# A change to a kernel

A Trainium2 kernel in raw Bass. Each change is traced through the code before it is run; then its result is given, and at the end why.

## The inputs

From the reference program:

~~~python
kernel_name = 'mk_gnn_preln_d2_gnn_r16_14cde9'
~~~

The reference program's inputs, by name, type and shape:

~~~text
x: float32 [3125, 256]
src: int32 [103125]
dst: int32 [103125]
edge_type_16: int32 [103125]
L0_gnn_W1: float32 [256, 256]
L0_gnn_b1: float32 [256]
L0_gnn_W2: float32 [256, 256]
L0_gnn_b2: float32 [256]
L0_gnn_W3: float32 [256, 256]
L0_gnn_b3: float32 [256]
L1_gnn_relvectors: float32 [16, 256]
L1_gnn_w_ih: float32 [768, 256]
L1_gnn_w_hh: float32 [768, 256]
L1_gnn_b_ih: float32 [768]
L1_gnn_b_hh: float32 [768]
~~~

## The kernel

This version passes the check below. Parts that the changes do not touch are left out, as marked.

~~~python
from contextlib import ExitStack
import concourse.bass as bass
from concourse import mybir
ALU = mybir.AluOpType
ACT = mybir.ActivationFunctionType
AX_X = mybir.AxisListType.X
F32, F16, I32 = mybir.dt.float32, mybir.dt.float16, mybir.dt.int32
RMAX = bass.bass_isa.ReduceOp.max
P = 128
EPS = 1e-5
BANK = 512
QUARTERS = 4
SUPER = QUARTERS * P
WINDOW = 20
# ... lines 15 to 23 left out
REL_BANK, OUT_BANK = 4, 5
# ... lines 25 to 31 left out
LOADS = 4
BLOCK = 32
# ... lines 34 to 42 left out
def program(nc, x, src, dst, rel, convs, relvec, w_ih_t, w_hh_t, b_ih, b_hh, x1_dram, table_dram, mixed_dram, out):
    N, D = x.shape
    E = src.shape[0]
    R = relvec.shape[0]
    T = -(-N // P)
    TAIL = N - (T - 1) * P
    NS = -(-E // SUPER)
    Q = -(-NS // P)
# ... lines 51 to 55 left out
    CW = (N + WINDOW) // 2 * 2
    HALVES = D // P
    G = 3 * D
    CHUNK = BANK
    NC = -(-N // CHUNK)
# ... lines 61 to 66 left out
    SP, PE, DVE, ACTE, POOL = nc.sync, nc.tensor, nc.vector, nc.scalar, nc.gpsimd
    def rows(t):
        return P if t < T - 1 else TAIL
    with ExitStack() as ctx:
# ... lines 71 to 74 left out
        count = sb("count", [P, T, CW], F16)
# ... lines 76 to 79 left out
        bias = [params[:, (2 * HALVES + i) * D:(2 * HALVES + i + 1) * D] for i in range(3)]
        agg = sb("agg", [P, HALVES, CHUNK], F32)
        pair_a = sb("pair_a", [P, 8, P], F32)
        work, scaled = ([pair_a[:, 4 * i + 2 * k:4 * i + 2 * k + 2, :].rearrange("p a d -> p (a d)") for k in range(2)] for i in range(2))
        xt = [sb(f"xt{i}", [P, D], F32) for i in range(2)]
# ... lines 85 to 96 left out
        scales = sb("scales", [P, 8], F32)
# ... lines 98 to 100 left out
        ps = ctx.enter_context(nc.psum_tensor("ps", [P, 8, BANK], F32))
# ... lines 102 to 149 left out
        COUNT_ROWS = 32 + WINDOW
# ... lines 151 to 157 left out
        def piece(of, n, dt=F16):
# ... lines 159 to 175 left out
        SQUARE = GROUP * WINDOW
# ... lines 177 to 185 left out
        rel_rows = slice(REL_ROW, REL_ROW + R)
        chapter_counts = [node_a[rel_rows, T - 1, a, 0:CHAPTER * SQUARE].rearrange("p (g b k) -> p g b k", b=GROUP, k=WINDOW) for a in range(2)]
        NEAR, FAR = 3, 4
# ... lines 189 to 194 left out
        STAGE_AT = NEAR * SIZE
        far_stage = flat_b[:, STAGE_AT:STAGE_AT + FAR * 2 * P].rearrange("p (c a d) -> p c a d", c=FAR, a=2)
        PAIR_B_AT = STAGE_AT + FAR * 2 * P
        pair_b = flat_b[:, PAIR_B_AT:PAIR_B_AT + 2 * 8 * P].bitcast(F32).rearrange("p (a d) -> p a d", a=8)
# ... lines 199 to 216 stand in the diff
        pads_set = sem("pads_set")
        starts_in, nexts_in, src_in, dst_in, types_in, asked_in = (
            sem(n) for n in ("starts_in", "nexts_in", "src_in", "dst_in", "types_in", "asked_in"))
        limits_set, firsts_negated, words_made, words_turned, offsets_made = (sem(n) for n in (
# ... lines 221 to 263 left out
        def load_rows(engine, row, of, got):
            engine.dma_start(row[:, 0:Q - 1, :], of[0:whole * SUPER].rearrange("(q p e) -> p q e", p=P, e=SUPER)).then_inc(got, 16)
            engine.wait_ge(pads_set, PADS)
            for r0, r1 in ((0, rest // 16 * 16), (rest // 16 * 16, rest)):
                engine.dma_start(row[r0:r1, Q - 1, :], of[(whole + r0) * SUPER:(whole + r1) * SUPER].rearrange("(p e) -> p e", e=SUPER)).then_inc(got, 16)
            engine.dma_start(row[rest:rest + 1, Q - 1, 0:LEFT], of[FULL * SUPER:E].rearrange("(p e) -> p e", p=1)).then_inc(got, 16)
        def prepare_sp():
# ... lines 271 to 278 left out
            SP.dma_start(h1[0:TAIL, T - 1, :], x[(T - 1) * P:N, :]).then_inc(x_in[XG], 16)
        def load_params_sp():
            for i in range(2):
                SP.dma_start(weight[i], convs[i][0].rearrange("(f p) d -> p f d", p=P)).then_inc(w_in[i], 16)
            for i in range(3):
                SP.dma_start(bias[i], spread(convs[i][1])).then_inc(biases_in, 16)
# ... lines 285 to 321 left out
        def prepare_dve():
# ... lines 323 to 384 left out
            last = slice(SUPER - P, SUPER)
# ... lines 386 to 460 left out
        def prepare_pe():
            PE.wait_ge(ident16_made, 1)
            for bank, (row, ready, n) in enumerate(((low_r, rows_cast, 1), (rank_r, rows_cast, 1 + Q), (rel_r, rows_cast, 2 + Q),
# ... lines 464 to 466 left out
                for j in range(row.shape[2] // P):
                    for q in range(Q):
                        last = PE.transpose(quarter_bank[:, j, q * P:(q + 1) * P], row[:, q, j * P:(j + 1) * P], ident16[:, :])
                last.then_inc(rows_turned, 1)
            PE.wait_ge(words_made, 1)
            for q in range(Q):
                last = PE.matmul(ps[0:1, 6, q * P:(q + 1) * P], offset_word[:, q:q + 1], ident[:, :], start=(q == 0), stop=(q == Q - 1),
                                 skip_group_check=True)
            last.then_inc(words_turned, 1)
# ... lines 476 to 528 left out
            "h_made", "h_turned", "h_out", "rz_done", "nh_done", "nh_read", "n_done", "biased", "gates", "shared", "n_sum", "new_n", "z_used", "result"))
        h_in, h_stored = [sem(f"h_in{k}") for k in range(2)], [sem(f"h_stored{k}") for k in range(2)]
        state_turned, w_scaled = sem("state_turned"), sem("w_scaled")
        h_blocks = [bias[0], bias[1]]
        h_dram = table_dram.rearrange("n d -> (n d)")
# ... lines 534 to 552 stand in the diff
        def gru_begin_sp(order):
            for i in range(AHEAD):
                gru_load_sp(order, i)
        def gru_weights_sp():
            for of, rz, n in ((w_ih_t, w_ih_rz, w_ih_n), (w_hh_t, w_hh_rz, w_hh_n)):
                halves = of.rearrange("(f p) g -> p f g", p=P)
                SP.dma_start(rz, halves[:, :, 0:2 * D]).then_inc(gru_w_in, 16)
# ... lines 560 to 565 stand in the diff
            t, slot = order[i], i % AHEAD
            if stored and i + 2 < T:
                SP.wait_ge(nh_done, i + 1)
                state_load_sp(order, i + 2)
            SP.wait_ge(result, i + 1)
            SP.dma_start(out[t * P:t * P + rows(t), :], h_tile[slot][0:rows(t), :]).then_inc(out_done[slot], 16)
            if i + AHEAD < T:
                gru_load_sp(order, i + AHEAD)
# ... lines 574 to 592 left out
        def gru_tile_act(order, i, stored):
# ... lines 594 to 601 left out
            ACTE.activation(gate_rz[k][0:m, :], gate_rz[k][0:m, :], ACT.Sigmoid).then_inc(gates, 1)
# ... lines 603 to 605 left out
            ACTE.activation(new_share[k][0:m, :], gate_rz[k][0:m, D:2 * D], ACT.Copy, scale=-1.0, bias=1.0).then_inc(shared, 1)
# ... lines 607 to 610 left out
        def gru_turn_pe(order, i):
# ... lines 612 to 615 left out
            for f in range(HALVES):
                turned = PE.transpose(ps[:, H_BANK, f * P:f * P + m], h_tile[i % AHEAD][0:m, f * P:(f + 1) * P], ident[0:m, 0:m])
            turned.then_inc(h_turned, 1)
        def gru_tile_pe(order, i, sums, stored):
# ... lines 620 to 625 left out
                PE.wait_ge(n_sum, i - 1)
            rz, ni = RZ_BANK[k], ps[:, NI_BANK, 0:D]
            hs = [h_t[k][:, f, 0:m] for f in range(HALVES)]
            for f in range(HALVES):
# ... lines 630 to 636 stand in the diff
                done = PE.matmul(ps[0:m, rz, 0:2 * D], hs[f], w_hh_rz[:, f, :], start=False, stop=(f == HALVES - 1))
            done.then_inc(rz_done, 1)
            if i:
                PE.wait_ge(nh_read, i)
            for f in range(HALVES):
                done = PE.matmul(ps[0:m, NH_BANK, 0:D], hs[f], w_hh_n[:, f, :], start=(f == 0), stop=(f == HALVES - 1))
# ... lines 643 to 645 left out
            for f in range(HALVES):
                done = PE.matmul(ni[0:m, :], sums[f], w_ih_n[:, f, :], start=(f == 0), stop=(f == HALVES - 1))
# ... lines 648 to 650 left out
        def gru_tile_dve(order, i):
# ... lines 652 to 654 left out
            if i == 0:
                DVE.wait_ge(gru_b_in, 64)
                DVE.tensor_tensor(bias_rz, bias_rz, bias_rz2, ALU.add).then_inc(*dve_seq.up())
# ... lines 658 to 661 left out
            DVE.tensor_tensor(rz_gate[0:m, :], ps[0:m, rz, :], bias_rz[0:m, :], ALU.add).then_inc(biased, 1)
            DVE.wait_ge(nh_done, i + 1)
            DVE.tensor_tensor(v, ps[0:m, NH_BANK, 0:D], bias_hn[0:m, :], ALU.add).then_inc(nh_read, 1)
# ... lines 665 to 668 left out
            DVE.tensor_tensor(v, v, bias_in[0:m, :], ALU.add).then_inc(*dve_seq.up())
# ... lines 670 to 674 left out
            DVE.tensor_tensor(h, h, x1_tile[slot][0:m, :], ALU.add).then_inc(*dve_seq.up())
            DVE.wait_ge(new_n, i + 1)
            DVE.wait_ge(shared, i + 1)
            DVE.tensor_tensor(v, v, new_share[k][0:m, :], ALU.mult).then_inc(*dve_seq.up())
            DVE.wait_ge(*dve_seq.now)
            DVE.tensor_tensor(h, h, v, ALU.add).then_inc(result, 1)
        for engine in (SP, PE, DVE, ACTE, POOL):
# ... lines 682 to 700 left out
        sums_done, sums_out, conv_done, conv_read, node_scaled, node_high, node_ready = (sem(n) for n in (
# ... lines 702 to 704 left out
        first_summed, product_done, last_done, rest_done, rest_out, first_out, block_out, step_made = (sem(n) for n in (
            "first_summed", "product_done", "last_done", "rest_done", "rest_out", "first_out", "block_out", "step_made"))
# ... lines 707 to 712 left out
        chunks = [0, NC - 1, *range(1, NC - 1)]
        tiles_of = {c: list(range(c * CHUNK // P, min((c + 1) * CHUNK // P, T))) for c in range(NC)}
        order = [t for c in chunks for t in tiles_of[c]]
        place = {t: i for i, t in enumerate(order)}
        done_before = [sum(len(tiles_of[c]) for c in chunks[:i]) for i in range(NC + 1)]
# ... lines 718 to 757 left out
        RANKS = ps[0:COUNT_ROWS, 5, 0:EACH // 2].rearrange("p (j s) -> p j s", j=2)
        CNT, HIST = ps[:, 5, 0:WINDOW * Q], ps[:, 5, WINDOW * Q:WINDOW * Q + T]
# ... lines 760 to 762 left out
        COLUMNS = ps[:, 7, :].rearrange("p (i d) -> p i d", i=2)
# ... lines 764 to 780 left out
        def build_pe():
            PE.wait_ge(keys_out, 5)
            for s in range(NS):
                k, i = s // BATCH % PAIRS_KEPT, s % 2
                due = early_products[products_after[s - 1] if s else 0:products_after[s]]
                between = due if s + 1 < NS else []
# ... lines 787 to 818 left out
        def relations_pe(g):
            if g:
                PE.wait_ge(rel_out, g)
            for j in range(QUARTERS):
                last = PE.matmul(ps[0:SQUARE, REL_BANK, 0:SQUARE], group_rows(g, j).rearrange("p m k i -> p (m k i)"),
# ... lines 824 to 826 left out
        def beside_pe(beat):
            if beat < WINDOW:
                PE.wait_ge(ranks_ready, beat + 2)
                ranks = rank_is[beat].rearrange("p (j s) -> p j s", j=QUARTERS)
                for h in range(2):
                    row = 32 * h + beat
                    last = PE.matmul(RANKS, picks[:, COUNT_ROWS - 1 - row:2 * COUNT_ROWS - 1 - row], ranks[:, 2 * h:2 * h + 2, :],
# ... lines 834 to 836 left out
            if beat == COUNTS_AT:
                PE.wait_ge(counts_out, 1)
                for q in range(Q):
                    for j in range(2):
                        last = PE.matmul(CNT[0:lanes(q), q * WINDOW:(q + 1) * WINDOW], counts_t[0:COUNT_ROWS, j, q * P:q * P + lanes(q)],
# ... lines 842 to 844 left out
            if 0 <= t < T:
# ... lines 846 to 851 left out
                for f in range(HALVES):
                    last = PE.transpose(turned(t)[:, f, 0:m], h1[0:m, t, f * P:(f + 1) * P], ident[0:m, 0:m])
                last.then_inc(x_turned, 1)
            t = beat - WEIGH_AT
            if 0 <= t < T:
# ... lines 857 to 863 left out
                for f in range(HALVES):
                    last = PE.matmul(weighed(t)[0:m, :], turned_x(t)[:, f, 0:m], w_early[0][:, f, :], start=(f == 0), stop=(f == HALVES - 1))
                last.then_inc(x_weighted, 1)
            if beat == HIST_AT:
                PE.wait_ge(hist_due, 2)
                for w in range(WINDOW):
                    for q in range(Q):
                        part, pair = divmod(w, WINDOW // 2)
                        last = PE.matmul(HIST, low_of[q][part][0:lanes(q), pair // 2, :, pair % 2],
# ... lines 873 to 875 left out
            if beat == COLUMNS_AT:
                PE.wait_ge(abs_made, 2)
                for i in range(2):
                    for f in range(HALVES):
                        last = PE.matmul(COLUMNS[:, i, :], xt[0][:, 0:P], agg[:, i, f * D:(f + 1) * D], start=(f == 0), stop=(f == HALVES - 1),
                                         skip_group_check=True)
                last.then_inc(abs_summed, 1)
        def early_product_pe(u, t):
# ... lines 884 to 891 left out
            last = PE.matmul(out_slot(u)[0:m, :], count[:, t, u * P:u * P + m], node_a[:, t, :, :].rearrange("p a d -> p (a d)"),
# ... lines 893 to 1057 left out
        def build_act():
# ... lines 1059 to 1061 left out
            for s in range(NS):
# ... lines 1063 to 1067 left out
                to = count[:, :, bass.ds(start_of[s % LOADS], WINDOW)]
# ... lines 1069 to 1171 left out
        H_LAYER = HALVES * NC
# ... lines 1173 to 1182 left out
        def sums_pe(h, nodes, c, f, tail_rows, sources, first, last, ready_at, between):
            cols = min(CHUNK, N - c * CHUNK)
# ... lines 1185 to 1212 left out
        def conv_pe(j, i, t, at_col, sums):
# ... lines 1214 to 1218 left out
            done.then_inc(conv_done, 1)
# ... lines 1220 to 1223 left out
        def layers_pe():
            PE.wait_ge(win_written, NS)
            PE.wait_ge(chunk_looped, 1)
            for u in range(EARLY, T):
                m = rows(u)
                PE.wait_ge(conv_read, u - OUT_SLOTS + 1)
                for t in range(T):
                    last = PE.matmul(out_slot(u)[0:m, :], count[:, t, u * P:u * P + m], node_a[:, t, :, :].rearrange("p a d -> p (a d)"),
                                     start=(t == 0), stop=(t == T - 1))
                last.then_inc(conv_done, 1)
            def last_convs(layer):
                def between(n):
                    if n == CONVS_AT:
                        convs_pe(layer, (layer - 1) * H_LAYER, NC - 1)
                return between
            for layer, nodes in ((1, node_b), (2, node_a)):
                h0 = (layer - 1) * H_LAYER
                tail_rows = REL_ROW if layer == 1 else DOUBLED
                for i, c in enumerate(chunks):
# ... lines 1243 to 1245 left out
                    for f in range(HALVES):
# ... lines 1247 to 1249 left out
                        if f == 0 and i:
                            convs_pe(layer, h0, i - 1)
# ... lines 1252 to 1257 left out
        def convs_pe(layer, h0, i):
            c = chunks[i]
            PE.wait_ge(sums_out, h0 + HALVES * (i + 1))
            PE.wait_ge(w_in[layer], 16)
            for t in tiles_of[c]:
                conv_pe(layer * T + place[t], layer, t, t * P - c * CHUNK, agg)
# ... lines 1264 to 1270 stand in the diff
        def columns_of(p, half):
            return slice(p * FREED + half * CHUNK, p * FREED + (half + 1) * CHUNK)
        def block(p, half, odd):
            return count[:, odd:T - 1:2, columns_of(p, half)]
        T1, B11, B21, B22, T2, T3, T4 = range(NEAR + FAR)
        OF_BLOCK = {T1: (1, 0), B11: (0, 0), B21: (0, 1), B22: (0, 1), T2: (1, 0), T3: (1, 0), T4: (1, 1)}
        PRODUCTS = [(T1, B11, B21, T4, T2, B22, T3), (B11, T1, B21, T2, B22, T4, T3)]
        BLOCKS_OUT = ("t1", "c11", "t2", "c12", "t3", "c21", "c22")
        STEPS = ("s2", "s4", "s3")
        def product_at(p, which):
            if which == "last":
                return last_done, p + 1
            return product_done, 7 * p + PRODUCTS[p > 0].index(which) + 1
        def block_out_at(p, which):
            return block_out, 7 * p + BLOCKS_OUT.index(which) + 1
        def step_at(p, which):
            return step_made, 3 * p + STEPS.index(which) + 1
# ... lines 1288 to 1309 left out
        def rest_pe():
            cols = slice((T - 1) * P, N)
            for f, whole in enumerate(((B11, B21), (B11, T1, B22))):
                to = ps[:, 4, f * P:f * P + TAIL]
# ... lines 1314 to 1326 left out
        def last_tail_pe(p):
            PE.wait_ge(*block_out_at(p, "t3"))
            tail_pe(p, T3, 1, 1).then_inc(last_done, 1)
        def paired_sums_first_pe(p):
# ... lines 1331 to 1352 left out
            PE.wait_ge(far_in[B22 - NEAR], 16)
            rest_pe()
            PE.wait_ge(far_in[T2 - NEAR], 16)
            PE.wait_ge(*step_at(p, "s2"))
            product_pe(p, T2, range(PAIRED), True, nothing).then_inc(product_done, 1)
            PE.wait_ge(*block_out_at(p, "t1"))
            PE.wait_ge(*step_at(p, "s4"))
            product_pe(p, B22, range(PAIRED), False, nothing)
            tail_pe(p, B22, 1, 0).then_inc(product_done, 1)
            PE.wait_ge(far_in[T3 - NEAR], 16)
            PE.wait_ge(*block_out_at(p, "t2"))
            PE.wait_ge(*step_at(p, "s3"))
            product_pe(p, T3, range(PAIRED), False, nothing).then_inc(product_done, 1)
        def paired_sums_next_pe(p):
            n, every = gru_before(p - 1), range(PAIRED)
            if p > 1:
                PE.wait_ge(*block_out_at(p - 1, "c21"))
            product_pe(p, B11, every, True, nothing).then_inc(product_done, 1)
            if p == 1:
                last_tail_pe(0)
            PE.wait_ge(*block_out_at(p - 1, "c12"))
            product_pe(p, T1, every, True, nothing).then_inc(product_done, 1)
            PE.wait_ge(*block_out_at(p - 1, "c11"))
# ... lines 1376 to 1383 stand in the diff
            PE.wait_ge(*block_out_at(p, "t1"))
            PE.wait_ge(*step_at(p, "s4"))
            product_pe(p, B22, every, False, nothing)
            tail_pe(p, B22, 1, 0).then_inc(product_done, 1)
# ... lines 1388 to 1394 left out
            PE.wait_ge(*block_out_at(p, "t2"))
            PE.wait_ge(*step_at(p, "s3"))
            product_pe(p, T3, every, False, nothing).then_inc(product_done, 1)
# ... lines 1398 to 1401 left out
        def gru_pe(n):
# ... lines 1403 to 1407 left out
            else:
                PE.wait_ge(*block_out_at(p, "c22" if half else "c12"))
# ... lines 1410 to 1417 left out
        def step_dve(p, which):
            to, of, after = {"s2": (block(p, 1, 0), block(p, 0, 0), T1), "s4": (block(p, 0, 1), block(p, 1, 0), B21),
                             "s3": (block(p, 1, 0), block(p, 1, 1), T2)}[which]
            DVE.wait_ge(*product_at(p, after))
            DVE.wait_ge(first_summed, p + 1)
            if which != "s2":
                DVE.wait_ge(*step_at(p, STEPS[STEPS.index(which) - 1]))
            DVE.tensor_tensor(to, to, of, ALU.subtract).then_inc(step_made, 1)
        def block_dve(p, which):
            blocks_of = block_sums[p % 2]
            to, of, plus, after = {"t1": (BLOCK_22, T1, first_sum, T1), "c11": (BLOCK_11, B21, first_sum, B21),
# ... lines 1429 to 1431 left out
            DVE.wait_ge(*product_at(p, after))
            DVE.wait_ge(first_out, p + 1)
            if which in ("c12", "c21", "c22"):
                DVE.wait_ge(*block_out_at(p, {"c12": "t2", "c21": "t3", "c22": "t1"}[which]))
            DVE.scalar_tensor_tensor(out=blocks_of[to], in0=ps[:, bank_of(p, of), :], scalar=scales[:, 5:6], in1=plus,
                                     op0=ALU.mult, op1=ALU.add).then_inc(block_out, 1)
        def node_factor_dve(i):
            DVE.tensor_scalar(dscale[:, :], dinv[:, :], scales[:, i:i + 1], None, ALU.mult).then_inc(*dve_seq.up())
            DVE.wait_ge(*dve_seq.now)
        def relu_tiles_dve(layer, tiles, first, nodes_next):
            for n, t in enumerate([*tiles, None]):
                if n:
                    before, j = tiles[n - 1], first + n - 1
                    mb, kb = rows(before), before % 2
                if t is not None:
                    m, k = rows(t), t % 2
                    DVE.wait_ge(conv_done, first + n + 1)
                    if first + n >= 2:
                        DVE.wait_ge(node_scaled, first + n - 1)
                    DVE.scalar_tensor_tensor(out=work[k][0:m, :], in0=ps[0:m, 4 + (first + n) % 4, 0:D], scalar=dinv[0:m, t:t + 1],
                                             in1=bias[layer][0:m, :], op0=ALU.mult, op1=ALU.add).then_inc(conv_read, 1)
# ... lines 1453 to 1462 left out
        def layers_dve():
# ... lines 1464 to 1475 left out
            relation = slice(REL_ROW, REL_ROW + R)
            DVE.wait_ge(conv_done, 2 * T)
            DVE.memset(node_b[:, T - 1, :, :], 0.0).then_inc(rel_cleared, 1)
            DVE.wait_ge(rel_high, 1)
            DVE.scalar_tensor_tensor(out=node_b[relation, T - 1, 1, :], in0=xt[0][relation, :], scalar=scales[relation, 2:3],
                                     in1=node_b[relation, T - 1, 0, :], op0=ALU.mult, op1=ALU.subtract).then_inc(rel_table, 1)
            for i, c in enumerate(chunks):
                if i + 1 < NC:
                    loops_dve(i, c)
                norm_dve(i, c)
            last = tiles_of[chunks[-1]]
            step_dve(0, "s2")
# ... lines 1488 to 1504 stand in the diff
                step_dve(p, "s2")
                block_dve(p, "t1")
                block_dve(p, "c11")
                step_dve(p, "s4")
                gru_tile_dve(gru_order, n)
                block_dve(p, "t2")
                step_dve(p, "s3")
                gru_tile_dve(gru_order, n + 1)
                block_dve(p, "c12")
                for g in range(n + 2, n + 6):
                    gru_tile_dve(gru_order, g)
# ... lines 1516 to 1523 left out
        def loops_dve(i, c):
            DVE.wait_ge(sums_done, H_LAYER + HALVES * (i + 1))
            loops(ALU.subtract, tiles_of[c][0], tiles_of[c][-1] + 1).then_inc(chunk_looped, 1)
# ... lines 1527 to 1529 left out
        def state_dve(t):
            n, m = place[t], blocks(t) * BLOCK
            if n >= 2:
                DVE.wait_ge(*stores_of(order, n - 2))
            for f in range(HALVES):
                done = DVE.transpose(h_blocks[n % 2][0:m, f * P:(f + 1) * P], shaped_tile(t)[0:m, f, :])
            done.then_inc(state_turned, 1)
# ... lines 1537 to 1540 left out
        def pair_mix_dve(i):
            pair = pairs[i % 2]
            DVE.wait_ge(x1_shaped, place[2 * i + 1] + 1)
# ... lines 1544 to 1548 left out
        def pair_low_dve(i):
            pair, to = pairs[i % 2], far_of(i)
# ... lines 1551 to 1553 left out
            DVE.tensor_tensor(to[:, :, 1, :], pair[:, NEAR:NEAR + FAR, :], to[:, :, 0, :], ALU.subtract).then_inc(pair_ready, 1)
        def far_of(i):
            return far_stage if i < EARLY_PAIRS else far[:, :, i, :, :]
        def norm_dve(nth, c):
            tiles = tiles_of[c]
            cols = slice(tiles[0], tiles[-1] + 1)
            for t in tiles:
# ... lines 1561 to 1563 left out
                DVE.wait_ge(conv_done, j + 1)
# ... lines 1565 to 1567 left out
                DVE.scalar_tensor_tensor(out=work[k][0:m, :], in0=ps[0:m, 4 + j % 4, 0:D], scalar=dinv[0:m, t:t + 1],
                                         in1=bias[2][0:m, :], op0=ALU.mult, op1=ALU.add).then_inc(conv_read, 1)
# ... lines 1570 to 1577 left out
            DVE.tensor_scalar(newt[:, 3, cols], moments[:, cols, 1], EPS, None, ALU.add).then_inc(*root_due.up())
# ... lines 1579 to 1582 left out
            DVE.tensor_scalar(newt[:, 0, cols], rstd[:, cols], scales[:, 2:3], None, ALU.mult).then_inc(*dve_seq.up())
            DVE.tensor_scalar(newt[:, 1, cols], negmr[:, cols], scales[:, 2:3], None, ALU.mult).then_inc(norm_ready, 1)
            if c == NC - 1:
                m = rows(T - 1)
                DVE.wait_ge(node_high, 2 * T + 1)
                DVE.tensor_tensor(node_b[0:m, T - 1, 1, :], scaled[0][0:m, :], node_b[0:m, T - 1, 0, :], ALU.subtract).then_inc(node_ready, 1)
                state_dve(T - 1)
                return
            of = [t // 2 for t in tiles[::2]]
# ... lines 1592 to 1598 left out
        def node_high_act(j, t, nodes_next):
            m, k = rows(t), t % 2
            ACTE.wait_ge(node_scaled, j + 1)
            ACTE.activation(nodes_next[0:m, t, 0, :], scaled[k][0:m, :], ACT.Copy).then_inc(node_high, 1)
        def sums_act(h, to, cols, inverse_scale):
            ACTE.wait_ge(sums_done, h + 1)
            ACTE.activation(to[:, 0:cols], ps[:, sums_bank(h)[0], 0:cols], ACT.Copy, scale=inverse_scale).then_inc(sums_out, 1)
        def layers_act():
            for u in range(EARLY, T):
                out_shape_act(u)
            for i, c in enumerate(chunks):
                if i:
                    for t in tiles_of[chunks[i - 1]]:
                        node_high_act(T + place[t], t, node_a)
                    ACTE.wait_ge(conv_done, T + done_before[i])
                for f in range(HALVES):
                    sums_act(HALVES * i + f, agg[:, f, :], min(CHUNK, N - c * CHUNK), scales[:, 3:4])
            for t in tiles_of[chunks[NC - 1]]:
                node_high_act(T + place[t], t, node_a)
            relation = slice(REL_ROW, REL_ROW + R)
            ACTE.wait_ge(rel_cleared, 1)
            ACTE.wait_ge(rel_again, 16)
# ... lines 1621 to 1634 stand in the diff
            for f in range(HALVES):
                ACTE.activation(rest_sum[:, f, 0:TAIL], ps[:, 4, f * P:f * P + TAIL], ACT.Copy, scale=scales[:, 5:6]).then_inc(rest_out, 1)
            for p in range(1, 3):
                first_sum_act(p)
                if p == 1:
                    ACTE.wait_ge(gru_w_in, 64)
                    ACTE.activation(w_hh_all, w_hh_all, ACT.Copy, scale=scales[:, 5:6]).then_inc(w_scaled, 1)
                for n in range(gru_before(p - 1), gru_before(p)):
                    gru_tile_act(gru_order, n, True)
            for n in range(gru_before(2), T):
                gru_tile_act(gru_order, n, True)
        def first_sum_act(p):
            ACTE.wait_ge(*product_at(p, B11))
            if p:
                ACTE.wait_ge(*block_out_at(p - 1, "t3"))
# ... lines 1650 to 1656 stand in the diff
            ACTE.wait_ge(norm_ready, chunks.index(c) + 1)
            if c == NC - 1:
                m, n = rows(T - 1), place[T - 1]
                ACTE.wait_ge(pair_ready, 2 * PAIRS_BEFORE_TAIL)
                ACTE.wait_ge(state_turned, n)
# ... lines 1662 to 1667 stand in the diff
                if i >= 2:
                    ACTE.wait_ge(pair_ready, 2 * (i - 1))
                    ACTE.wait_ge(state_turned, place[2 * i - 3] + 1 if i > PAIRS_BEFORE_TAIL + 1 else place[T - 1] + 1)
                    ACTE.wait_ge(node_ready, 2 * T + 1)
                for t in (2 * i, 2 * i + 1):
                    ACTE.activation(shaped_tile(t), x_tile[place[t] % XS][:, :].rearrange("p (f d) -> p f d", f=HALVES), ACT.Relu, bias=newt[:, 1, t:t + 1],
                                    scale=newt[:, 0, t:t + 1]).then_inc(x1_shaped, 1)
            for i in of:
                pair = pairs[i % 2]
                ACTE.wait_ge(pair_mixed, i + 1)
                ACTE.activation(near[:, :, i, 0, :], pair[:, 0:NEAR, :], ACT.Copy).then_inc(pair_high, 1)
                if i < EARLY_PAIRS:
                    ACTE.wait_ge(far_stored, 16 * i)
# ... lines 1681 to 1686 stand in the diff
            to_low_rows(count[:, T - 1, 0:N], count[0:TAIL, T - 1, 0:N], tail_doubled)
            SP.wait_ge(node_ready, T + place[T - 1] + 1)
            to_low_rows(node_a[:, T - 1, 0, :], node_a[0:TAIL, T - 1, 1, :], low_moved)
            SP.wait_ge(rel_table, 1)
# ... lines 1691 to 1699 left out
            for c in chunks:
                if c == chunks[-1]:
                    SP.wait_ge(sums_done, 2 * H_LAYER)
                    SP.wait_ge(far_stored, 16 * EARLY_PAIRS)
                    for which in (T4, T2, B22, T3):
                        SP.dma_start(far[:, which - NEAR, 0:EARLY_PAIRS, :, :],
                                     mixed_dram.rearrange("i p (c a d) -> p c i a d", c=FAR, a=2)[:, which - NEAR, :, :, :]).then_inc(far_in[which - NEAR], 16)
                for t in tiles_of[c]:
                    n = place[t]
                    SP.wait_ge(x1_added, n + 1)
                    SP.dma_start(x1_dram[t * P:t * P + rows(t), :], x_tile[n % XS][0:rows(t), :]).then_inc(x1_out[n % XS], 16)
                for t in tiles_of[c]:
                    if place[t] + XS < T:
                        load_x(place[t] + XS)
                for i in sorted({t // 2 for t in tiles_of[c] if t < 2 * EARLY_PAIRS}):
# ... lines 1715 to 1730 stand in the diff
        def fast_pool():
            for t in range(1, T, 2):
                m = rows(t)
                POOL.wait_ge(x_summed, min(t // 6, XG) + 1)
# ... lines 1735 to 1742 left out
            for s in range(NS):
# ... lines 1744 to 1753 left out
                to = count[rel_rows, T - 1, bass.ds(start_of[at_place % LOADS], WINDOW)]
                POOL.tensor_tensor(to, to, chapter_counts[chapter % 2][:, at_place // GROUP, at_place % GROUP, :], ALU.add).then_inc(rel_placed, 1)
# ... lines 1756 to 1821 left out
        def block_pe(k, nth, f, layer, table, relations):
            PE.wait_ge(hot_here, 1)
            PE.sem_inc(hot_here, -1)
            if table is None:
                for t in range(T):
                    m = rows(t)
                    last = PE.matmul(ps[0:m, 0, t:t + 1], hot[0:k, t * P:t * P + m], ones_g[0:k, 0:1], start=False,
                                     stop=False, skip_group_check=True)
            else:
                PE.wait_ge(message_here[layer].sem, nth * 16 + (message_here[layer].n + 16))
                for c, start, cols in banks:
                    last = PE.matmul(ps[:, c, 0:cols], message[0:k, f * P:(f + 1) * P], hot[0:k, start:start + cols],
                                     start=False, stop=False, skip_group_check=True)
            if relations:
                PE.wait_ge(row_here.sem, nth * 16 + (row_here.n + 16))
                for c, start, cols in banks:
                    last = PE.matmul(ps[:, c, 0:cols], relation_row[0:k, f * P:(f + 1) * P], hot[0:k, start:start + cols],
# ... lines 1839 to 1878 left out
        def product_pe(t, w):
            settle(PE)
            for f in range(HALVES):
                last = PE.matmul(ps[0:rows(t), 7, 0:D], sums[:, f, t * P:t * P + rows(t)], w[:, f, :], start=(f == 0),
# ... lines 1883 to 1896 left out
        def residual_dve(t):
# ... lines 1898 to 1903 left out
            DVE.tensor_tensor(xt[k][0:m, :], xt[k][0:m, :], work[k][0:m, :], ALU.add).then_inc(*dve_seq.up())
            DVE.wait_ge(*dve_seq.now)
        def store_x1_sp(t):
            m, k = rows(t), t % 2
            SP.wait_ge(*dve_seq.now)
            SP.dma_start(x1_dram[t * P:t * P + m, :], xt[k][0:m, :]).then_inc(*x1_stored[k].up())
        def moments_dve(t):
            m, k = rows(t), t % 2
            DVE.bn_stats(stats[0:m, k, :], xt[k][0:m, :]).then_inc(*dve_seq.up())
# ... lines 1913 to 1921 left out
        def norm_relu_act(t, to, of):
            m = rows(t)
            settle(ACTE)
            ACTE.activation(to[0:m, t, :], of, ACT.Relu, bias=negmr[0:m, t:t + 1], scale=rstd[0:m, t:t + 1]).then_inc(*act_seq.up())
        with nc.Else():
# ... lines 1927 to 1944 left out
            POOL.iota(node_iota_i, pattern=[[1, N]], base=0, channel_multiplier=0).then_inc(numbered, 1)
# ... lines 1946 to 1971 left out
            for t in range(T):
# ... lines 1973 to 1979 left out
                norm_relu_act(t, b32, xt[t % 2][0:rows(t), :])
            sum_all(3, b32, False, True)
            settle(SP)
            SP.wait_ge(*x1_stored[0].now)
# ... lines 1984 to 1989 stand in the diff
                gru_tile_pe(range(T), n, [sums[:, f, n * P:n * P + rows(n)] for f in range(HALVES)], False)
                gru_tile_dve(range(T), n)
                gru_tile_act(range(T), n, False)
                gru_tile_sp(range(T), n, False)
# ... lines 1994 to 1996 left out
def kernel(**inputs):
    import numpy as np
    import concourse.bacc as bacc
    from concourse import mybir as mb
# ... lines 2001 to 2003 left out
    for name in _INPUTS:
        a = np.asarray(inputs[name])
        if name in ("L1_gnn_w_ih", "L1_gnn_w_hh"):
            a = a.T
        a = np.ascontiguousarray(a)
        arrays[f"in_{name}"] = a
        ap[name] = nc.dram_tensor(f"in_{name}", a.shape, mb.dt.from_np(a.dtype), kind="ExternalInput").ap()
# ... lines 2011 to 2017 stand in the diff
            ap["L1_gnn_w_hh"], ap["L1_gnn_b_ih"], ap["L1_gnn_b_hh"], x1, table, mixed, out)
    result = run_bass_kernel_spmd(nc, [arrays], core_ids=[0])
    return result.results[0]["out_0"]
~~~

## The check

Each version is built for the chip and then run in the instruction-level simulator with its race detector on. The run must end, and the outputs must be finite and agree with the reference within bounds. A version can fail by a data race, a semaphore race, a deadlock, NaN or inf, wrong values, a read of memory that it has not written, or a refusal by the build. The simulator fills memory that was never written with NaN and refuses most reads of bytes that still belong to an earlier tile. The race detector takes semaphore waits and drains, with what follows from them, as order. Queue order serves between TensorE's matmuls and transposes, except in the row-tile case below; on another engine it does not order a compute instruction's write after an earlier compute instruction's read, whatever the distance. It also counts as data races, when nothing orders them, two engines on one PSUM bank and 32-partition quadrant, reads included; two matmuls from different row tiles of one tiling mode into one bank and quadrant; and two Pool instructions in which different Q7 cores both read or both write the same 16 partitions, the cores being counted from each operand's start partition. A wait on an engine's compute instruction covers its earlier compute instructions. Most reads of SBUF or PSUM bytes last written under another tensor's name are refused, padding included.

## Change 1, to the kernel above

~~~diff
--- before.py
+++ after.py
@@ -199,18 +199,19 @@
         pairs = [pair_a[:, :, :], pair_b]
         assert T == 2 * PAIRED + 1 and PAIR_B_AT + 2 * 8 * P <= (T - 1) * 2 * D and FAR * SIZE <= T * 2 * D
         FREED = 2 * CHUNK
-        PIECES = 13
-        def freed(k, n=1):
-            return count[:, k:k + n, 0:FREED].bitcast(F32)
-        w_ih_rz, w_ih_n = freed(0, 2), freed(2)[:, 0, :].rearrange("p (f d) -> p f d", f=HALVES)
-        w_hh_all, w_hh_rz, w_hh_n = freed(3, 3), freed(3, 2), freed(5)[:, 0, :].rearrange("p (f d) -> p f d", f=HALVES)
-        bias_rz, bias_rz2 = freed(6)[:, 0, :], freed(8)[:, 0, :]
-        bias_in, bias_hn = freed(9)[:, 0, 0:D], freed(9)[:, 0, D:2 * D]
-        h_t = [freed(10)[:, 0, k * D:(k + 1) * D].rearrange("p (f n) -> p f n", f=HALVES) for k in range(2)]
-        gate_rz = [freed(7)[:, 0, :], bias_rz2]
-        new_share = [bias[0], freed(12)[:, 0, 0:D]]
-        x1_tile = [xt[0][:, :], xt[1][:, :], freed(11)[:, 0, 0:D]]
-        h_tile = [scaled[0], scaled[1], freed(11)[:, 0, D:2 * D]]
+        PIECES = 16
+        def freed(t, n=1):
+            return count[:, t:t + 2 * n - 1:2, 0:FREED].bitcast(F32)
+        w_ih_rz, w_ih_n = freed(1, 2), freed(5)[:, 0, :].rearrange("p (f d) -> p f d", f=HALVES)
+        w_hh_all, w_hh_rz, w_hh_n = freed(7, 3), freed(7, 2), freed(11)[:, 0, :].rearrange("p (f d) -> p f d", f=HALVES)
+        bias_rz, bias_rz2 = freed(13)[:, 0, :], freed(15)[:, 0, :]
+        bias_in, bias_hn = freed(2)[:, 0, 0:D], freed(2)[:, 0, D:2 * D]
+        h_t = [pair_b[:, 4 + 2 * k:6 + 2 * k, :] for k in range(2)]
+        gate_rz = [freed(0)[:, 0, :], bias_rz2]
+        new_share = [bias[0], pair_b[:, 2:4, :].rearrange("p a d -> p (a d)")]
+        block_sums_b = [freed(t)[:, 0, :] for t in (8, 10, 12, 14)]
+        x1_tile = [xt[0][:, :], xt[1][:, :], freed(4)[:, 0, 0:D]]
+        h_tile = [scaled[0], scaled[1], freed(4)[:, 0, D:2 * D]]
         AHEAD = len(x1_tile)
         NH_BANK, H_BANK, RZ_BANK, NI_BANK = 2, 3, (4, 5), 6
         assert 2 * CHUNK == FREED and HALVES * P == D and 2 * D == CHUNK
@@ -534,19 +535,23 @@
         def blocks(t):
             return -(-rows(t) // BLOCK)
         def stores_of(order, i):
-            return h_stored[i % 2], 16 * sum(blocks(order[n]) for n in range(i % 2, i + 1, 2))
-        def turned_rows(t):
-            return h_dram[t * P * D:t * P * D + D * rows(t)]
+            return h_stored[i % 2], 16 * (i // 2 + 1)
+        def state_rows(t):
+            return h_dram[t * P * D:t * P * D + blocks(t) * BLOCK * D]
         def state_store_sp(order, i):
             t = order[i]
             SP.wait_ge(state_turned, i + 1)
-            to = turned_rows(t).rearrange("(j c n) -> c j n", c=BLOCK, n=rows(t))
-            for b in range(blocks(t)):
-                nodes = slice(b * BLOCK, min((b + 1) * BLOCK, rows(t)))
-                SP.dma_start(to[:, :, nodes], h_blocks[i % 2][b * BLOCK:(b + 1) * BLOCK, :].rearrange("c (j n) -> c j n", n=BLOCK)[:, :, 0:nodes.stop - nodes.start]).then_inc(h_stored[i % 2], 16)
+            SP.dma_start(state_rows(t).rearrange("(p d) -> p d", d=D), h_blocks[i % 2][0:blocks(t) * BLOCK, :]).then_inc(h_stored[i % 2], 16)
+        STATE_LOADS = P // BLOCK
+        def loads_of(order, i):
+            return h_in[i % 2], 16 * STATE_LOADS * sum(1 if rows(order[n]) == P else HALVES for n in range(i % 2, i + 1, 2))
         def state_load_sp(order, i):
-            m = rows(order[i])
-            SP.dma_start(h_t[i % 2][:, :, 0:m], turned_rows(order[i]).rearrange("(f p n) -> p f n", p=P, n=m)).then_inc(h_in[i % 2], 16)
+            t = order[i]
+            of = state_rows(t).rearrange("(b c f j n) -> j c f b n", c=BLOCK, f=HALVES, n=BLOCK, j=STATE_LOADS)
+            for j in range(STATE_LOADS):
+                to = h_t[i % 2][j * BLOCK:(j + 1) * BLOCK, :, :].rearrange("c f (b n) -> c f b n", n=BLOCK)[:, :, 0:blocks(t), :]
+                for f in [slice(0, HALVES)] if rows(t) == P else [slice(f, f + 1) for f in range(HALVES)]:
+                    SP.dma_start(to[:, f, :, :], of[j][:, f, :, :]).then_inc(h_in[i % 2], 16)
         def gru_load_sp(order, i):
             t = order[i]
             SP.dma_start(x1_tile[i % AHEAD][0:rows(t), :], x1_dram[t * P:t * P + rows(t), :]).then_inc(x1_in[i % AHEAD], 16)
@@ -560,6 +565,7 @@
                 SP.dma_start(n, halves[:, :, 2 * D:G]).then_inc(gru_w_in, 16)
             SP.dma_start(bias_rz, spread(b_ih[0:2 * D])).then_inc(gru_b_in, 16)
             SP.dma_start(bias_rz2, spread(b_hh[0:2 * D])).then_inc(gru_b_in, 16)
+        def gru_biases_sp():
             SP.dma_start(bias_in, spread(b_ih[2 * D:G])).then_inc(gru_b_in, 16)
             SP.dma_start(bias_hn, spread(b_hh[2 * D:G])).then_inc(gru_b_in, 16)
         def gru_tile_sp(order, i, stored):
@@ -630,7 +636,7 @@
                 PE.matmul(ps[0:m, rz, 0:2 * D], sums[f], w_ih_rz[:, f, :], start=(f == 0), stop=False)
             if stored:
                 PE.wait_ge(w_scaled, 1)
-                PE.wait_ge(h_in[k], 16 * (i // 2 + 1))
+                PE.wait_ge(*loads_of(order, i))
             else:
                 PE.wait_ge(h_out, i + 1)
             for f in range(HALVES):
@@ -1264,7 +1270,7 @@
         gru_order = [*range(0, 8), T - 1, *range(8, T - 1)]
         first_sum, rest_sum = far_stage.rearrange("p c a d -> p (c a d)").bitcast(F32), pair_b[:, 0:2, :]
         block_sums = [(agg[:, 0, :], agg[:, 1, :], *(weight[f].rearrange("p f d -> p (f d)") for f in range(2))),
-                      tuple(freed(PIECES + k)[:, 0, :] for k in range(4))]
+                      tuple(block_sums_b)]
         BLOCK_22, BLOCK_11, BLOCK_12, BLOCK_21 = range(4)
         def gru_before(p):
             return 8 * p + 1 if p else 0
@@ -1376,8 +1382,8 @@
             product_pe(p, B21, every, True, nothing)
             tail_pe(p, B21, 0, 0).then_inc(product_done, 1)
             PE.wait_ge(rest_out, 2)
+            PE.wait_ge(*block_out_at(p - 1, "c22"))
             gru_pe(n)
-            PE.wait_ge(*block_out_at(p - 1, "c22"))
             PE.wait_ge(*step_at(p, "s2"))
             product_pe(p, T2, every, True, nothing).then_inc(product_done, 1)
             gru_pe(n + 1)
@@ -1488,17 +1494,17 @@
             block_dve(0, "t1")
             block_dve(0, "c11")
             step_dve(0, "s4")
+            for t in last[:2]:
+                state_dve(t)
             block_dve(0, "t2")
             step_dve(0, "s3")
             block_dve(0, "c12")
-            for t in last[:2]:
+            for t in last[2:]:
                 state_dve(t)
             for k in range(XS):
                 DVE.wait_ge(x1_out[k], 16 * len(range(k, T, XS)))
             for which in ("t3", "c21", "c22"):
                 block_dve(0, which)
-            for t in last[2:]:
-                state_dve(t)
             loops_dve(NC - 1, chunks[-1])
             for p in range(1, 3):
                 n = gru_before(p - 1)
@@ -1621,14 +1627,14 @@
             ACTE.activation(node_b[relation, T - 1, 0, :], xt[0][relation, :], ACT.Copy, scale=scales[relation, 2:3]).then_inc(rel_high, 1)
             h0 = H_LAYER
             for i, c in enumerate(chunks):
+                cols = min(CHUNK, N - c * CHUNK)
+                ACTE.wait_ge(conv_done, 2 * T + done_before[i])
+                sums_act(h0 + HALVES * i, agg[:, 0, :], cols, scales[:, 4:5])
                 if i:
-                    norm_act(chunks[i - 1])
-                    ACTE.wait_ge(conv_done, 2 * T + done_before[i])
+                    norm_act(chunks[i - 1], lambda: sums_act(h0 + HALVES * i + 1, agg[:, 1, :], cols, scales[:, 4:5]))
                 else:
-                    ACTE.wait_ge(conv_done, 2 * T)
-                for f in range(HALVES):
-                    sums_act(h0 + HALVES * i + f, agg[:, f, :], min(CHUNK, N - c * CHUNK), scales[:, 4:5])
-            norm_act(chunks[NC - 1])
+                    sums_act(h0 + 1, agg[:, 1, :], cols, scales[:, 4:5])
+            norm_act(chunks[NC - 1], None)
             first_sum_act(0)
             ACTE.wait_ge(state_turned, T)
             ACTE.wait_ge(rest_done, 1)
@@ -1650,7 +1656,7 @@
             else:
                 ACTE.wait_ge(far_stored, 16 * EARLY_PAIRS)
             ACTE.activation(first_sum, ps[:, bank_of(p, B11), :], ACT.Copy, scale=scales[:, 5:6]).then_inc(first_out, 1)
-        def norm_act(c):
+        def norm_act(c, between):
             tiles = tiles_of[c]
             cols = slice(tiles[0], tiles[-1] + 1)
             inverse_root_act(newt[:, 3, cols], [newt[:, q, cols] for q in range(3)])
@@ -1662,6 +1668,7 @@
                 ACTE.activation(scaled[0][0:m, :], x_tile[n % XS][0:m, :], ACT.Relu, bias=newt[0:m, 1, T - 1:T], scale=newt[0:m, 0, T - 1:T]).then_inc(x1_shaped, 1)
                 ACTE.wait_ge(x1_shaped, n + 1)
                 ACTE.activation(node_b[0:m, T - 1, 0, :], scaled[0][0:m, :], ACT.Copy).then_inc(node_high, 1)
+                between()
                 return
             of = [t // 2 for t in tiles[::2]]
             for i in of:
@@ -1681,6 +1688,8 @@
                 else:
                     ACTE.wait_ge(sums_done, 2 * H_LAYER)
                 ACTE.activation(far_of(i)[:, :, 0, :], pair[:, NEAR:NEAR + FAR, :], ACT.Copy).then_inc(pair_high, 1)
+                if between and i == of[0]:
+                    between()
         def layers_sp():
             SP.wait_ge(conv_done, T)
             SP.wait_ge(sums_done, H_LAYER)
@@ -1715,16 +1724,26 @@
                     SP.wait_ge(pair_ready, 2 * i + 2)
                     SP.dma_start(mixed_dram[i, :, :], far_stage.rearrange("p c a d -> p (c a d)")).then_inc(far_stored, 16)
                 for t in tiles_of[c]:
-                    state_store_sp(order, place[t])
+                    if c != chunks[-1]:
+                        state_store_sp(order, place[t])
+            SP.wait_ge(*product_at(0, B22))
+            SP.wait_ge(*step_at(0, "s3"))
+            gru_weights_sp()
             for k in range(XS):
                 SP.wait_ge(x1_out[k], 16 * len(range(k, T, XS)))
-            SP.wait_ge(*product_at(0, "last"))
-            gru_weights_sp()
-            gru_begin_sp(gru_order)
+            for i in range(2):
+                gru_load_sp(gru_order, i)
+            for t in tiles_of[chunks[-1]]:
+                state_store_sp(order, place[t])
+            for i in range(2):
+                SP.wait_ge(state_turned, T)
+                SP.wait_ge(*stores_of(order, place[gru_order[i]]))
+                state_load_sp(gru_order, i)
+            SP.wait_ge(*product_at(0, T3))
+            gru_biases_sp()
+            gru_load_sp(gru_order, 2)
             for i in (T - 2, T - 1):
                 SP.wait_ge(*stores_of(order, i))
-            for i in range(2):
-                state_load_sp(gru_order, i)
             for n in range(T):
                 gru_tile_sp(gru_order, n, True)
             gru_end_sp()
@@ -1984,6 +2003,7 @@
             SP.wait_ge(*x1_stored[1].now)
             gru_begin_sp(range(T))
             gru_weights_sp()
+            gru_biases_sp()
             for engine in (PE, DVE, ACTE):
                 settle(engine)
             for n in range(T):
@@ -2011,7 +2031,7 @@
     shape = tuple(arrays["in_x"].shape)
     out = nc.dram_tensor("out_0", shape, mb.dt.float32, kind="ExternalOutput").ap()
     x1 = nc.dram_tensor("x1_scratch", shape, mb.dt.float32, kind="Internal").ap()
-    table = nc.dram_tensor("table_scratch", shape, mb.dt.float32, kind="Internal").ap()
+    table = nc.dram_tensor("table_scratch", (-(-shape[0] // P) * P, shape[1]), mb.dt.float32, kind="Internal").ap()
     mixed = nc.dram_tensor("mixed_scratch", (10, 128, 1024), mb.dt.float16, kind="Internal").ap()
     convs = [(ap[f"L0_gnn_W{i}"], ap[f"L0_gnn_b{i}"]) for i in (1, 2, 3)]
     program(nc, ap["x"], ap["src"], ap["dst"], ap["edge_type_16"], convs, ap["L1_gnn_relvectors"], ap["L1_gnn_w_ih"],
~~~

### Trace

Step 1. The diff, hunk by hunk.
- `freed` now takes alternate rows of `count`. `h_t` and `new_share[1]` move into `pair_b`; `block_sums_b` takes rows 8, 10, 12, 14; `PIECES` becomes 16.
- The state store becomes one DMA per tile, the load becomes 4 or 8. `stores_of` and `loads_of` recount.
- The `bias_in` and `bias_hn` loads split off into `gru_biases_sp`; `gru_tile_pe` waits on `loads_of`.
- The PE wait for `c22` moves ahead of `gru_pe(n)`.
- DVE turns `last[:2]` before `block_dve(0, "t2")` and `last[2:]` before the `x1_out` waits.
- ACT issues `sums_act` for half 0 before `norm_act` and half 1 inside it.
- SP loads weights, x1 tiles and states earlier. The fallback calls `gru_biases_sp`, and `table` gains padded rows.

Step 2. Numbers. `gru_before` gives 0, 9, 17, 25, and `mixed` has 10 early pairs, so T=25, PAIRED=12, D=256 and NC=7. The chunks run 0, 6, 1..5, and `order` is 0-3, 24, 4..23. The last chunk holds tiles 20..23 at places 21..24.

Step 3. Are the freed rows dead when they are overwritten? Weights go to odd rows 1 to 11 and the rz biases to 13 and 15, columns 0..1023. Odd half 0 is last read by B22, and odd half 1 by T4 and step s3. SP waits for `product_at(0, B22)` (T4 is earlier in `PRODUCTS[0]`) and `step_at(0, "s3")`. Even rows 2 and 4 are written after `product_at(0, T3)`, the last reader of `block(0, 1, 0)`. Rows 8 to 14 are written by blocks of p=1, whose products follow T3 on PE. The body of `tail_pe` is left out.

Step 4. Is the state layout right? The DVE transpose works on 32×32 blocks: row b*32+c, column f*128+j*32+n holds feature f*128+j*32+c of node b*32+n. The store keeps (p d), so the load's `(b c f j n) -> j c f b n` matches. Its target `h_t[j*32:(j+1)*32]`, f, (b n) is feature by node. The tail's padding nodes are stored, and the padded table holds them; PE reads only `0:m`.

Step 5. Load counts. A full tile posts 4*16=64, the tail 8*16=128. `loads_of` sums the same amounts by parity. Load i+2 is issued after `nh_done` i+1, so PE has already passed wait i and increments do not mix. `stores_of` gives 16*(i//2+1), 208 for place 24 and 192 for place 23. The next store of one parity needs a turn that waited for the previous one, so 16 at place 0 means that store alone.

Step 6. Do the early x1 and x loads hit live data? `h_tile[0]` and `h_tile[1]` are blocks 4..7 of `pair_a`, still holding pair 10 (tiles 20 and 21). DVE turns these before s3, and SP has waited for s3. The ACT copies of that pair precede `pair_low_dve`, which reads their output and comes before `step_dve(0, "s2")`. The `x1_out` waits stand before the loads, which covers stores from the x tiles.

Step 7. `h_t` in `pair_b`. SP waits for `state_turned` T before `state_load_sp`, so pair 11 is turned and its far parts are made. `rest_sum` is blocks 0:2, `new_share[1]` 2:4 and `h_t` 4:8, with no overlap. ACT waits for `state_turned` T before it writes there.

Step 8. Deadlock on the new order? `state_dve(20)` and `state_dve(21)` need stores 19 and 20, both issued in the chunk-4 trip. SP then needs B22 and s3, which do not need tiles 22 or 23 turned. It stores places 21 and 22; DVE turns places 23 and 24 after those stores, and SP goes on. T3 needs block t2, s3 and `far_in[T3 - NEAR]`, whose load SP issues before these stores. The moved `c22` wait is supplied for p=1 by DVE before its first GRU tile; for p=2 the supplying lines are left out. No cycle shows.

Step 9. ACT reorder. `sums_act(i, half 0)` waits for `conv_done` 2T+`done_before[i]`, so `agg[:, 0]` has been read. Those convolutions need at most `norm_dve(i-2)`'s reads, and `norm_act(i-2)` is already issued. Each path calls `between` once: after `of[0]`, or in the tail branch. The cumulative `sums_out` order is kept.

Step 10. What of the bytes that the last stores read? `h_blocks = [bias[0], bias[1]]`, and place 24 is even, so the store of tile 23 reads `bias[0]`. `new_share = [bias[0], ...]` still has its first entry there, and `gru_tile_act(gru_order, 0, True)` writes it with `ACTE.activation(new_share[k][0:m, :], ...)`. Before the change, SP waited for both final stores and only then issued `state_load_sp` for GRU tiles 0 and 1. Store completion therefore reached ACT through `h_in`, PE and DVE.

Now SP issues store 24 and waits for `state_turned` T, `stores_of(order, 0)` = 16 and `stores_of(order, 1)` = 16. It then issues the loads. The wait for 208 on `h_stored[0]` stands after the loads, the biases and `gru_load_sp(gru_order, 2)`, just before the `gru_tile_sp` loop.

Step 11. Could another wait bring that completion to ACT? PE tile 0 waits for `h_in` 64, `w_scaled` and block results. DVE waits for `gru_b_in` 64, PE and ACT. `state_dve(23)` waits only for the store of place 22. `gru_tile_sp(0)` can affect tile 2 at the earliest. ACT's `state_turned` T precedes the store's read. Both DMAs are on the SP queue, but the Trainium skill's page "DMA: Bandwidth & Descriptors" says that completion is not FIFO per issuing engine and that only the full 16 means all data landed. So the later load's `h_in` does not cover the store's read. Parts of `gru_tile_act` are left out; the printed lines contain no such wait.

Step 12. The fallback settles PE, DVE and ACT before it uses the moved buffers, and loads all four biases. Its further layout is left out.

Step 13. Weighing. Layout, counts and slot frees hold. What remains is ACT's write of `new_share[0]` over `bias[0]` against the SP store of tile 23, unordered since the `h_stored` waits fell behind the loads. In time the store probably finishes first, so values would stay right, but the detector goes by order. The forecast is a data race, held back by the unseen ACT lines and by how the detector treats one DMA queue.

Verdict before the run: it fails with a data race (chance of passing: 40 in 100).

### Result

The version passed the check.

## Why change 1 passed

A near version failed with a data race:

~~~text
PsumBankConflict: PSUM bank conflict (core 0): PE WRITE(ps) and the earlier DVE READ(ps) both use PSUM bank 2, partitions 0-31, and nothing orders them: the earlier instruction is DVE instruction #1015 and engine PE is only synchronized with DVE instructions through #1014.
[cut]
~~~

From that version to this one:

~~~diff
--- before.py
+++ after.py
@@ -1383,6 +1383,6 @@
             tail_pe(p, B21, 0, 0).then_inc(product_done, 1)
             PE.wait_ge(rest_out, 2)
+            PE.wait_ge(*block_out_at(p - 1, "c22"))
             gru_pe(n)
-            PE.wait_ge(*block_out_at(p - 1, "c22"))
             PE.wait_ge(*step_at(p, "s2"))
             product_pe(p, T2, every, True, nothing).then_inc(product_done, 1)
~~~

The place most easily broken is PSUM bank 2, `NH_BANK`. On the first pass (p=1), `gru_pe(n)` runs GRU tile 0, which writes that bank, while DVE may still be reading pass 0's last blocks through `ps[:, bank_of(p, of), :]`.

Before the change, `state_dve` for `last[2:]` followed `block_dve(0, "c22")` on DVE. The state loads waited for the last state stores, and those stores waited for `state_turned`. PE's `h_in` wait therefore covered the `c22` read before the NH matmuls.

The change turns those tiles before `t3`, `c21` and `c22`, so `h_in` no longer covers `c21` or `c22`. `PE.wait_ge(*block_out_at(p - 1, "c22"))` now stands before `gru_pe(n)` and restores the order.

The near version kept that wait after `gru_pe(n)`. Its message names a PE write and DVE read #1015 on bank 2, with PE synchronized only through #1014. The printed waits already bring PE through block `t3`: `last_tail_pe(0)` waits for it. The read is therefore `c21` or `c22`, and the number directly after #1014 suggests `c21`. `bank_of` is not printed, so this is not certain, but a wait for `c22` covers both, since DVE issues `c22` last. The deciding rule is the checker's: two engines on one bank and quadrant need an order. The PSUM page says such an overlap raises a hardware error on trn2.

The trace in hindsight. Step 11 went wrong. It applied "completion is not FIFO per issuing engine" to a store that only reads `bias[0]`. The DMA page also says that, within one queue of one SDMA engine, a later descriptor's completion guarantees that an earlier one has finished reading. The last store spans 128 partitions. The later loads that GRU tile 0 waits for, `bias_in` and `bias_hn` over 128 partitions and `h_t` in groups of 32, likely use the same 16 engines on the SP queue. Their full counts would then cover the store's read before ACT writes `new_share[0]`. The passing version has the alleged overlap in space, but the run reports no race. That the detector uses this same rule is likely, not shown; a wait in the omitted ACT lines is not excluded. Step 13 repeats the error when it calls that write and the store's read unordered.

Step 8 treated the moved `c22` wait only as a deadlock risk. It never asked which read the wait protects. `NH_BANK, H_BANK, RZ_BANK, NI_BANK = 2, 3, (4, 5), 6`, together with the moved `for t in last[2:]` loop, gave reason to ask before the run, though the bank of each block stands in the unprinted `bank_of`.

To carry over. When work that used to follow a PSUM read on an engine is moved ahead of it, check which waits on that work also covered the read, and find the wait that now covers it. For a DMA whose source is overwritten, treat finished reads and finished writes separately, as the DMA page does.
